# A change to a kernel

A Trainium2 kernel in raw Bass. Each change is traced through the code before it is run; then its result is given, and at the end why.

## The kernel

This version passes the check below. Parts that the changes do not touch are left out, as marked.

~~~python
from contextlib import ExitStack, contextmanager
import numpy as np
import concourse.bass as bass
from concourse import mybir
F32 = mybir.dt.float32
F16 = mybir.dt.float16
BF16 = mybir.dt.bfloat16
I32 = mybir.dt.int32
ALU = mybir.AluOpType
ACT = mybir.ActivationFunctionType
AX = mybir.AxisListType
ds = bass.ds
P = 128
D = 128
BIG = 3.0e38
LN_EPS = 1e-05
class Chain:
    def __init__(self, eng, sem, done=0):
        self.eng, self.sem, self.done, self.offset = eng, sem, done, 0
    def link(self, ins):
        ins.then_inc(self.sem, 1)
        self.done += 1
        self.eng.wait_ge(self.sem, self.offset + self.done)
    def mark(self, ins):
        ins.then_inc(self.sem, 1)
        self.done += 1
    def settle(self):
        self.eng.wait_ge(self.sem, self.offset + self.done)
    def enter(self, i, steps):
        self.offset, self.first, self.steps = i * steps, self.done, steps
# ... lines 31 to 33 left out
def flat(ap):
    return ap.rearrange("p a b -> p (a b)")
def over_last(ap, n):
    return ap.unsqueeze(2).to_broadcast([ap.shape[0], ap.shape[1], n])
def over_mid(ap, n):
    return ap.unsqueeze(1).to_broadcast([ap.shape[0], n, ap.shape[1]])
# ... lines 40 to 42 left out
def signal(nc, name):
    num = turn.pop(0)
    handle = nc.alloc_semaphore(name=name, num=num)
    yield handle
    nc.gpsimd.sem_clear(handle)
    nc.release_semaphore(handle)
    turn.append(num)
def free(eng, *sems, by=1):
    for sem in sems:
# ... lines 52 to 54 left out
        self.N, self.E = nodes, edges
        self.NT = -(-nodes // P)
        self.NP = self.NT * P
        self.EP = max(p for p in range(1, P + 1) if edges % p == 0 and (edges // p) % 4 == 0)
        self.ET = edges // self.EP
        most = (edges + self.NT * (P - 1)) // P
# ... lines 61 to 64 left out
        self.row = sb(f"{name}_row", [P, s.T], I32)
# ... lines 66 to 88 left out
        def _(dve):
            chain = Chain(dve, k.s_const)
            dve.wait_ge(k.s_iota, 4)
            chain.link(dve.tensor_scalar(k.upto[:, :], k.ident[:, :], 0.0, -1.0, ALU.is_le, ALU.mult))
            chain.link(dve.tensor_scalar(k.ident[:, :], k.ident[:, :], 0.0, None, ALU.is_equal))
            chain.link(dve.memset(k.ones16[:, :], 1.0))
            chain.link(dve.memset(k.zeros16[:, :], 0.0))
            chain.link(dve.memset(k.ones[:, :], 1.0))
def bucket_edges(nc, k, order, key_d, node_d, type_d, name, refine):
    s = k.s
    T, NT, EP, ET = s.T, s.NT, s.EP, s.ET
    CH = 500
    NCH = NT * ET // CH
    half = NCH // 4
# ... lines 103 to 105 left out
        def sb(n, shape, dt):
            return ctx.enter_context(nc.sbuf_tensor(f"{name}_{n}", shape, dt))
        def sem(n):
            return ctx.enter_context(signal(nc, f"{name}_{n}"))
# ... lines 110 to 113 left out
        low = sb("low", [EP, ET], I32)
        bucket = sb("bucket", [EP, ET], F16)
        U = sb("U", [EP, ET], F32)
        W = sb("W", [EP, ET], F32)
# ... lines 118 to 120 left out
        outer = ExitStack()
# ... lines 122 to 136 left out
            s_in = sem("s_in")
# ... lines 138 to 141 left out
            s_out = sem("s_out")
# ... lines 143 to 223 left out
        PER, SETS = 4, 4
# ... lines 225 to 229 left out
        s_w = [sem(f"s_w{h}") for h in range(SETS)]
# ... lines 231 to 308 left out
def sort_tiles(nc, k, order):
    s = k.s
    T = s.T
    B = -(-T // P)
# ... lines 313 to 315 left out
    with ExitStack() as ctx:
        def sb(n, shape, dt):
            return ctx.enter_context(nc.sbuf_tensor(f"st_{n}", shape, dt))
        def sem(n):
            return ctx.enter_context(signal(nc, f"st_{n}"))
# ... lines 321 to 333 left out
        s_d, s_key = sem("s_d"), sem("s_key")
        s_bc, s_less, s_rank, s_hot, s_mv, s_out = (pair_of(n) for n in (
            "s_bc", "s_less", "s_rank", "s_hot", "s_mv", "s_out"))
# ... lines 337 to 346 left out
        with nc.Block() as block:
            @block.vector
            def _(dve):
                c = Chain(dve, s_d)
                U, W = k.pair[:, :, 0], k.pair[:, :, 1]
# ... lines 352 to 367 left out
                def spread(i, h):
                    dve.wait_ge(s_rank[h], i + 2)
                    dve.wait_ge(s_mv[h], i + 1)
                    dve.tensor_tensor(hot[:, h, :, :], over_mid(k.iota[:, :], G),
                                      over_last(k.psum[:, 4 + h, 0:G], P), ALU.is_equal).then_inc(s_hot[h], 1)
# ... lines 373 to 429 left out
        s_tr, s_rows, s_flags, s_back, s_cuts, s_d2 = (
            sem(n) for n in ("s_tr", "s_rows", "s_flags", "s_back", "s_cuts", "s_d2"))
        s_wide, s_oh, s_w, s_ohs, s_ws = (pair_of(n) for n in ("s_wide", "s_oh", "s_w", "s_ohs", "s_ws"))
        rows = sb("rows", [P, B, P], F32)
# ... lines 434 to 510 left out
class Kit:
    def __init__(self, nc, ctx, s):
        self.s = s
        def sb(n, shape, dt):
            return ctx.enter_context(nc.sbuf_tensor(n, shape, dt))
        self.sb = sb
        self.iota = sb("iota", [P, P], F32)
        self.iota16 = sb("iota16", [P, s.T], F16)
        self.iota_p = sb("iota_p", [P, 1], F32)
        self.ident = sb("ident", [P, P], F32)
        self.upto = sb("upto", [P, P], F16)
        self.ones16 = sb("ones16", [P, P], F16)
        self.zeros16 = sb("zeros16", [P, P], F16)
        self.ones = sb("ones", [P, P], F32)
        self.psum = ctx.enter_context(nc.psum_tensor("psum", [P, 8, 512], F32))
# ... lines 526 to 535 left out
            def _(pe):
                for c in range(chunks):
                    if c >= 8:
                        pe.wait_ge(s_taken[c % 2], (c - 8) // 2 + 1)
                    produce(pe, c, c % 8).then_inc(s_full, 1)
            @block.scalar
            def _(act):
                for c in range(0, chunks, 2):
                    act.wait_ge(s_full, c + 1)
                    take(lambda dst, src: act.activation(dst, src, ACT.Copy), c, c % 8).then_inc(s_taken[0], 1)
            @block.vector
            def _(dve):
                for c in range(1, chunks, 2):
                    dve.wait_ge(s_full, c + 1)
                    take(lambda dst, src: dve.tensor_copy(dst, src), c, c % 8).then_inc(s_taken[1], 1)
def chunked(n, size):
    return [(a, min(size, n - a)) for a in range(0, n, size)]
def transpose_all(nc, k, name, src, dst):
    parts = chunked(k.s.NT, 4)
    def produce(pe, c, bank):
        a, n = parts[c]
        for j in range(n):
            last = pe.transpose(k.psum[:, bank, j * P:(j + 1) * P], src[:, a + j, :], k.ident[:, :])
        return last
    def take(copy, c, bank):
        a, n = parts[c]
        return copy(dst[:, a * P:(a + n) * P], k.psum[:, bank, 0:n * P])
    banked(nc, k, name, len(parts), produce, take)
# ... lines 564 to 571 left out
    def take(copy, c, bank):
        a, n = parts[c]
        return copy(flat(dst[:, a:a + n, :]), k.psum[:, bank, 0:n * P])
# ... lines 575 to 585 left out
    def take(copy, c, bank):
        a, n = parts[c]
        return copy(dst(a, n), k.psum[:, bank, 0:n * width].rearrange("p (a b) -> p a b", b=width))
    banked(nc, k, name, len(parts), produce, take)
def typed_linear(nc, k, name, x_t, w_d, out, silu=False):
# ... lines 591 to 596 left out
        s_w = ctx.enter_context(signal(nc, f"{name}_s_w"))
# ... lines 598 to 603 left out
            def _(sp):
                sp.dma_start(w[:, :, :], w_d.rearrange("t i o -> i t o")).then_inc(s_w, 16)
# ... lines 606 to 625 left out
            def _(act):
                act.wait_ge(s_mm, types)
                if silu:
                    act.activation(xm[:, 0, :], acc, ACT.Sigmoid).then_inc(s_sig, 1)
                else:
                    act.activation(out[:, :], acc, ACT.Copy)
def layer_norm(nc, k, name, x, gain=None, shift=None):
    s = k.s
    NT = s.NT
# ... lines 635 to 639 left out
        s_d = ctx.enter_context(signal(nc, f"{name}_s_d"))
# ... lines 641 to 659 left out
            def _(act):
                act.wait_ge(s_x, 1)
                act.activation(sq[:, :, :], x[:, :, :], ACT.Square).then_inc(s_a, 1)
                act.wait_ge(s_x, 2)
                act.activation(r[:, :], v[:, :], ACT.Sqrt).then_inc(s_a, 1)
GRP = 4
# ... lines 666 to 671 left out
def attend_rows(nc, k, name, order, rows, table, width, score, at, heads, queries, acc, peaks=None):
    s = k.s
    NT = s.NT
# ... lines 675 to 680 left out
    HW = hw + 1
    FW = heads * HW
    SLOTS = TG + 1
# ... lines 684 to 695 left out
    with ExitStack() as ctx:
        def sb(n, shape, dt):
            return ctx.enter_context(nc.sbuf_tensor(f"{name}_{n}", shape, dt))
        def sem(n):
            return ctx.enter_context(signal(nc, f"{name}_{n}"))
# ... lines 701 to 709 left out
        prod = sb("prod", [P, 2, GRP * qw], F32)
        scores = sb("scores", [P, 2, lanes], F32)
# ... lines 712 to 718 left out
        top = sb("top", [P, heads, SLOTS], F32)
# ... lines 720 to 724 left out
        peak = sb("peak", [P, GRP * heads], F32)
# ... lines 726 to 1152 left out
NEG_SLOPE = 0.2
def load_rows(nc, k, name, pairs, fill=()):
    with ExitStack() as ctx:
        s_in = ctx.enter_context(signal(nc, f"{name}_s_in"))
        with nc.Block() as block:
            @block.sync
            def _(sp):
                for dst, src in pairs:
                    sp.dma_start(dst, src).then_inc(s_in, 16)
                sp.wait_ge(s_in, 16 * len(pairs))
            @block.vector
            def _(dve):
                for where, value in fill:
                    dve.memset(where, value)
def row_bcast(vec):
    return vec.unsqueeze(0).to_broadcast([P, vec.shape[0]])
def steps(nc, name, body):
    with ExitStack() as ctx:
        s_d = ctx.enter_context(signal(nc, f"{name}_s_d"))
        with nc.Block() as block:
            @block.vector
            def _(dve):
                body(Chain(dve, s_d).link, dve)
def relation_weights(nc, k, name, w_d, pri_d, out, pri):
    heads, rels, hs = w_d.shape[0], w_d.shape[1], w_d.shape[2]
    with ExitStack() as ctx:
        s_z = ctx.enter_context(signal(nc, f"{name}_s_z"))
        s_in = ctx.enter_context(signal(nc, f"{name}_s_in"))
        s_d = ctx.enter_context(signal(nc, f"{name}_s_d"))
        n_in = 16 * heads * (2 if pri is not None else 1)
        with nc.Block() as block:
            @block.vector
            def _(dve):
                dve.memset(out[:, :, :], 0.0).then_inc(s_z, 1)
                if pri is not None:
                    c = Chain(dve, s_d)
                    dve.wait_ge(s_in, n_in)
                    c.link(dve.tensor_scalar(pri[:, :], pri[:, :], 1.0 / float(np.sqrt(hs)), None, ALU.mult))
                    c.link(dve.tensor_tensor(out[:, :, :], out[:, :, :], over_last(pri[:, :], D), ALU.mult))
            @block.sync
            def _(sp):
                sp.wait_ge(s_z, 1)
                for h in range(heads):
                    at = slice(h * hs, (h + 1) * hs)
# ... lines 1197 to 1200 left out
def relation_table(nc, k, name, k_t, v_t, wk, wv, table):
    s = k.s
    rels = wk.shape[1]
    half = rels // 2
    rows = table.rearrange("(n r) c -> n r c", r=rels)
# ... lines 1206 to 1231 left out
            def _(act):
                for j in range(s.NT):
                    empty(act, j, 0, lambda d, x: act.activation(d, x, ACT.Copy)).then_inc(s_a, 1)
            @block.vector
            def _(dve):
                for j in range(s.NT):
                    empty(dve, j, 1, lambda d, x: dve.tensor_copy(d, x)).then_inc(s_v, 1)
            @block.sync
            def _(sp):
                for j in range(s.NT):
                    sp.wait_ge(s_a, j + 1)
                    sp.wait_ge(s_v, j + 1)
                    sp.dma_start(rows[j * P:(j + 1) * P, :, :], out[:, j % 2, :, :]).then_inc(s_st[j % 2], 16)
                sp.wait_ge(s_st[0], 16 * ((s.NT + 1) // 2))
                sp.wait_ge(s_st[1], 16 * (s.NT // 2))
def store_table(nc, k, name, src, table, fill=()):
    load_rows(nc, k, name, [(table.rearrange("(t p) c -> p t c", p=P), src)], fill)
def graph_transformer(nc, k, l, X, order, W, table):
    s = k.s
    NT, NP = s.NT, s.NP
    heads, rels = W["pri"].shape[1], W["pri"].shape[2]
    FW = D + heads
    n = f"g{l}"
    with ExitStack() as outer:
        def sb(nm, shape, dt, where=outer):
            return where.enter_context(nc.sbuf_tensor(f"{n}_{nm}", shape, dt))
        acc = sb("acc", [P, NT * FW], F32)
        with ExitStack() as ctx:
            q3 = sb("q3", [P, 3, NP], BF16, ctx)
            with ExitStack() as c2:
                x_t = sb("x_t", [P, NP], F32, c2)
# ... lines 1263 to 1306 left out
                def _(act):
                    act.activation(sk[:, :], sk[:, :], ACT.Sigmoid).then_inc(s_sk, 1)
# ... lines 1309 to 1329 left out
def adjacency(nc, k, order, counts):
    s = k.s
    T, NT, NP = s.T, s.NT, s.NP
    RING, BATCH = 4, 16
    rows = counts.rearrange("(t p) c -> t p c", p=P)
    parts = columns_of(NP)
    half = 4 * 512
    acc = flat(k.psum[:, :, :])
    with ExitStack() as ctx:
        def sb(n, shape, dt):
            return ctx.enter_context(nc.sbuf_tensor(f"adj_{n}", shape, dt))
        def sem(n):
            return ctx.enter_context(signal(nc, f"adj_{n}"))
# ... lines 1343 to 1348 left out
        s_wide, s_hot, s_zero, s_tile, s_d = (sem(n) for n in ("s_wide", "s_hot", "s_zero", "s_tile", "s_d"))
# ... lines 1350 to 1353 left out
            def _(pool):
                pool.iota(wide[:, :], [[1, NP]], base=-(NP // 2), channel_multiplier=0,
                          allow_small_or_imprecise_dtypes=True).then_inc(s_wide, 1)
# ... lines 1357 to 1400 left out
            def _(sp):
                for j in range(NT):
                    for h in range(2):
                        sp.wait_ge(s_cum[h], j + 2)
                    sp.dma_start(rows[j], cum[:, j % 3, :]).then_inc(s_st[j % 3], 16)
                for h in range(3):
                    sp.wait_ge(s_st[h], 16 * ((NT + 2 - h) // 3))
def neighbours(nc, k, X, counts, adj_t, total, degree):
    s = k.s
    NT, NP = s.NT, s.NP
    RING = 3
    rows = counts.rearrange("(t p) c -> t p c", p=P)
# ... lines 1413 to 1415 left out
    before = {(side, j): i for i, (side, j, b, _, _) in reversed(list(enumerate(groups))) if b == sides[side][0][0]}
    WB = 4 * 512
    with ExitStack() as ctx:
        def sb(n, shape, dt):
            return ctx.enter_context(nc.sbuf_tensor(f"nb_{n}", shape, dt))
        def sem(n):
            return ctx.enter_context(signal(nc, f"nb_{n}"))
# ... lines 1423 to 1425 left out
        part = sb("part", [P, NT], F32)
        s_in = [sem(f"s_in{q}") for q in range(1 + RING)]
        s_st = [sem(f"s_st{h}") for h in range(2)]
        s_a, s_tr, s_act, s_total, s_d = (sem(n) for n in ("s_a", "s_tr", "s_act", "s_total", "s_d"))
        steps_of = [(side, j) for side in range(2) for j in range(NT)]
        def ends(i):
            side, j = steps_of[i]
            return before[side, j] + len(sides[side])
        def bank_of(g):
            side, _, b, _, _ = groups[g]
# ... lines 1436 to 1438 left out
        with nc.Block() as block:
            @block.sync
            def _(sp):
                def store(i):
                    side, j = steps_of[i]
                    at, n = sides[side][0][1], width(i)
# ... lines 1445 to 1448 left out
                for i, (side, j) in enumerate(steps_of):
                    at, n, q = sides[side][0][1], width(i), i % (RING + 1)
                    if i >= RING + 1:
                        sp.wait_ge(s_a, i - RING + 1)
                    sp.dma_start(cum[:, q, 0:n], rows[j][:, at:at + n]).then_inc(s_in[q], 16)
# ... lines 1454 to 1460 left out
            def _(dve):
                c = Chain(dve, s_d)
                c.link(dve.memset(degree[:, :], 0.0))
                def degrees(i):
                    side, j = steps_of[i]
                    at, n = sides[side][0][1] // P, width(i) // P
                    dve.wait_ge(s_act, ends(i))
                    c.link(dve.tensor_reduce(part[:, at:at + n], flip[:, i % 2, 0:n, :], AX.X, ALU.add))
                    c.link(dve.tensor_tensor(degree[:, at:at + n], degree[:, at:at + n], part[:, at:at + n], ALU.add))
                for i, (side, j) in enumerate(steps_of):
                    q, n = i % (RING + 1), width(i)
                    dve.wait_ge(s_in[q], 16 * (i // (RING + 1) + 1))
                    if i >= 2:
                        dve.wait_ge(s_tr, ends(i - 2))
                    if j == 0:
                        dve.tensor_copy(a[:, i % 2, 0:n], cum[:, q, 0:n]).then_inc(s_a, 1)
                    else:
                        dve.tensor_tensor(a[:, i % 2, 0:n], cum[:, q, 0:n], cum[:, (i - 1) % (RING + 1), 0:n],
                                          ALU.subtract).then_inc(s_a, 1)
# ... lines 1480 to 1486 left out
            def _(pe):
                for g, (side, j, b, at, n) in enumerate(groups):
# ... lines 1489 to 1495 left out
                    if j >= 1:
                        pe.wait_ge(s_act, g - len(sides[side]) + 1)
# ... lines 1498 to 1504 left out
            def _(act):
                for g, (side, j, b, at, n) in enumerate(groups):
                    i = side * NT + j
                    at -= sides[side][0][1]
                    if i >= 2 and g == before[side, j]:
                        act.wait_ge(s_st[i % 2], 16 * (i // 2))
                        act.wait_ge(s_d, 2 * (i - 1) + 1)
                    act.wait_ge(s_tr, g + 1)
                    act.activation(flip[:, i % 2, at // P:(at + n) // P, :],
                                   k.psum[:, bank_of(g), 0:n].rearrange("p (a b) -> p a b", b=P), ACT.Copy).then_inc(s_act, 1)
                    if g == before[1, 0] - 1:
                        act.activation(total[:, 0:WB], flat(k.psum[:, 0:4, :]), ACT.Copy).then_inc(s_total, 1)
def sage(nc, k, X, W, adj, adj_t):
    s = k.s
    NT = s.NT
    with ExitStack() as outer:
        def sb(nm, shape, dt, where=outer):
            return where.enter_context(nc.sbuf_tensor(f"sage_{nm}", shape, dt))
# ... lines 1523 to 1526 left out
        x_t = sb("x_t", [P, s.NP], F32)
# ... lines 1528 to 1530 left out
        bias = sb("bias", [P, 2, D], F32)
# ... lines 1532 to 1539 left out
        def finish(link, dve):
# ... lines 1541 to 1556 left out
class Stream:
    def __init__(self, nc, ctx, name, matrix, ring):
        self.rows = matrix.rearrange("(t p) c -> t p c", p=P)
        self.ring, self.asked, self.n = ring, 0, matrix.shape[0] // P
        self.parts = len(columns_of(matrix.shape[1]))
        self.buf = ctx.enter_context(nc.sbuf_tensor(f"{name}_buf", [P, ring, matrix.shape[1]], F32))
        self.s_in = [ctx.enter_context(signal(nc, f"{name}_in{q}")) for q in range(ring)]
        self.s_used = ctx.enter_context(signal(nc, f"{name}_used"))
    def ask(self, sp):
        g = self.asked
        self.asked += 1
        if g >= self.ring:
            sp.wait_ge(self.s_used, self.parts * (g - self.ring + 1))
        sp.dma_start(self.buf[:, g % self.ring, :], self.rows[g % self.n]).then_inc(self.s_in[g % self.ring], 16)
# ... lines 1571 to 1573 left out
        def _(sp):
            for q in range(stream.ring):
                stream.ask(sp)
def dense_sum(nc, k, name, r, rounds, M, stream, out_t):
    s = k.s
    NT, NP = s.NT, s.NP
    parts = columns_of(NP)
    done = len(parts) * ((r + 1) * NT - 1)
    with nc.Block() as block:
        @block.sync
        def _(sp):
            while stream.asked < min((r + 1) * NT + stream.ring, rounds * NT):
                stream.ask(sp)
        @block.tensor
        def _(pe):
            for j in range(NT):
                g = r * NT + j
                q = g % stream.ring
                pe.wait_ge(stream.s_in[q], 16 * (g // stream.ring + 1))
                for b, at, n in parts:
                    pe.matmul(k.psum[:, b, 0:n], M[:, j, :], stream.buf[:, q, at:at + n],
                              start=j == 0, stop=j == NT - 1).then_inc(stream.s_used, 1)
        @block.scalar
        def _(act):
            for b, at, n in parts:
                if b % 2 == 0:
                    act.wait_ge(stream.s_used, done + b + 1)
                    act.activation(out_t[:, at:at + n], k.psum[:, b, 0:n], ACT.Copy)
        @block.vector
        def _(dve):
            for b, at, n in parts:
                if b % 2 == 1:
                    dve.wait_ge(stream.s_used, done + b + 1)
                    dve.tensor_copy(out_t[:, at:at + n], k.psum[:, b, 0:n])
def gated_graph(nc, k, X, W, adj_t):
    s = k.s
    NT, NP = s.NT, s.NP
    rounds = W["weight"].shape[0]
    with ExitStack() as outer:
        def sb(nm, shape, dt, where=outer):
            return where.enter_context(nc.sbuf_tensor(f"ggn_{nm}", shape, dt))
# ... lines 1615 to 1617 left out
        bias = sb("bias", [P, 7, D], F32)
        H = sb("H", [P, NT, D], F32)
        h_t = sb("h_t", [P, NP], F32)
# ... lines 1621 to 1646 left out
def gru(nc, k, n, H, h_t, a_t, wt, bias):
    s = k.s
    parts = chunked(s.NT, 4)
    with ExitStack() as ctx:
        def sb(nm, shape, dt):
            return ctx.enter_context(nc.sbuf_tensor(f"{n}_{nm}", shape, dt))
        g = sb("gates", [P, 2, 4, 4, D], F32)
        t = sb("t", [P, 2, 4, D], F32)
        s_mm, s_g, s_rz, s_n, s_tanh, s_d = (ctx.enter_context(signal(nc, f"{n}_{x}"))
                                             for x in ("s_mm", "s_g", "s_rz", "s_n", "s_tanh", "s_d"))
        with nc.Block() as block:
            @block.tensor
            def _(pe):
                for c, (a, m) in enumerate(parts):
                    if c >= 2:
                        pe.wait_ge(s_g, c - 1)
                    for j in range(m):
                        bank = 4 * (c % 2) + j
# ... lines 1665 to 1671 left out
            def _(act):
                for c, (a, m) in enumerate(parts):
                    act.wait_ge(s_g, c + 1)
                    rz = g[:, c % 2, 0:m, 0:2, :]
                    act.activation(rz, rz, ACT.Sigmoid).then_inc(s_rz, 1)
                    act.wait_ge(s_n, c + 1)
                    act.activation(t[:, c % 2, 0:m, :], t[:, c % 2, 0:m, :], ACT.Tanh).then_inc(s_tanh, 1)
            @block.vector
            def _(dve):
                ch = Chain(dve, s_d)
                brow = bias[:, 0:3, :]
                for c, (a, m) in enumerate(parts):
# ... lines 1684 to 1693 left out
                    dve.tensor_tensor(tt, tt, g[:, c % 2, 0:m, 2, :], ALU.add).then_inc(s_n, 1)
# ... lines 1695 to 1699 left out
def gat(nc, k, n, in_t, ws, heads, width, att_src, att_dst, order, table, out):
    s = k.s
    NT = s.NT
    row = width + heads
    hw = width // heads
    with ExitStack() as outer:
        def sb(nm, shape, dt, where=outer):
            return where.enter_context(nc.sbuf_tensor(f"{n}_{nm}", shape, dt))
        peaks = sb("peaks", [P, NT * heads], F32)
        own = sb("own", [P, NT * heads], F32)
        to = sb("to", [P, NT, heads], F32)
        acc = sb("acc", [P, NT * row], F32)
        with ExitStack() as ctx:
            h = sb("h", [P, NT, row], F32, ctx)
            att = sb("att", [P, 2, width], F32, ctx)
            prod = sb("prod", [P, NT, width], F32, ctx)
# ... lines 1716 to 1729 left out
        with ExitStack() as ctx:
            to3 = sb("to3", [P, 3, NT * heads], BF16, ctx)
            rest = sb("rest", [P, NT * heads], F32, ctx)
            steps(nc, f"{n}_to3", lambda link, dve: split3_steps(
                link, dve, flat(to[:, :, :]), [to3[:, j, :] for j in range(3)], rest[:, :]))
            attend_rows(nc, k, f"{n}_e", order, order.node, table, row, "add", (0, width), heads, to3, acc[:, :], peaks[:, :])
        with ExitStack() as ctx:
            h = sb("h_again", [P, NT, width], F32, ctx)
            both = sb("both", [P, NT * heads], F32, ctx)
            den = sb("den", [P, NT * heads], F32, ctx)
            s_h, s_peak, s_exp, s_d = (ctx.enter_context(signal(nc, f"{n}_{x}")) for x in ("s_h", "s_peak", "s_exp", "s_d"))
            with nc.Block() as block:
                @block.sync
                def _(sp):
                    sp.dma_start(h[:, :, :], table.rearrange("(t p) c -> p t c", p=P)[:, :, 0:width]).then_inc(s_h, 16)
                @block.scalar
                def _(act):
                    act.wait_ge(s_peak, 1)
                    act.activation(peaks[:, :], peaks[:, :], ACT.Exp)
                    act.activation(own[:, :], own[:, :], ACT.Exp).then_inc(s_exp, 1)
                @block.vector
                def _(dve):
                    link = Chain(dve, s_d).link
                    link(dve.tensor_tensor(both[:, :], peaks[:, :], own[:, :], ALU.max))
                    dve.tensor_tensor(peaks[:, :], peaks[:, :], both[:, :], ALU.subtract)
                    dve.tensor_tensor(own[:, :], own[:, :], both[:, :], ALU.subtract).then_inc(s_peak, 1)
                    dve.wait_ge(s_exp, 1)
                    parts = acc[:, :].rearrange("p (t c) -> p t c", c=hw + 1)
                    link(dve.tensor_tensor(den[:, :].unsqueeze(2), parts[:, :, hw:hw + 1], peaks[:, :].unsqueeze(2), ALU.mult))
                    link(dve.tensor_tensor(den[:, :], den[:, :], own[:, :], ALU.add))
                    link(dve.reciprocal(den[:, :], den[:, :]))
                    dve.tensor_tensor(peaks[:, :], peaks[:, :], den[:, :], ALU.mult)
                    link(dve.tensor_tensor(own[:, :], own[:, :], den[:, :], ALU.mult))
                    mine = flat(h[:, :, :]).rearrange("p (t c) -> p t c", c=hw)
                    sums = flat(out[:, :, :]).rearrange("p (t c) -> p t c", c=hw)
                    dve.tensor_tensor(sums, parts[:, :, 0:hw], over_last(peaks[:, :], hw), ALU.mult)
# ... lines 1766 to 1817 stand in the diff
    full = s.N // P
    left = s.N - full * P
    with ExitStack() as ctx:
        raw_row = ctx.enter_context(nc.sbuf_tensor("raw_row", [P, s.N], I32))
        raw_col = ctx.enter_context(nc.sbuf_tensor("raw_col", [P, s.NT], I32))
        s_z = ctx.enter_context(signal(nc, "ln_s_z"))
        s_in = ctx.enter_context(signal(nc, "ln_s_in"))
        s_d = ctx.enter_context(signal(nc, "ln_s_d"))
        with nc.Block() as block:
            @block.vector
            def _(dve):
                link = Chain(dve, s_d).link
                dve.memset(X[:, full, :], 0.0)
                dve.memset(raw_col[:, :], -1)
                dve.memset(k.type_row[:, s.N:s.NP], -1.0).then_inc(s_z, 1)
                dve.wait_ge(s_in, 16 * 5)
                link(dve.tensor_copy(k.type_row[:, 0:s.N], raw_row[:, :]))
                link(dve.tensor_copy(k.type_col[:, :], raw_col[:, :]))
            @block.sync
            def _(sp):
                sp.wait_ge(s_z, 1)
                sp.dma_start(X[:, 0:full, :], x[0:full * P, :].rearrange("(t p) c -> p t c", p=P)).then_inc(s_in, 16)
                sp.dma_start(X[0:left, full, :], x[full * P:s.N, :]).then_inc(s_in, 16)
                sp.dma_start(raw_row[:, :], row_bcast(node_type)).then_inc(s_in, 16)
                with nc.allow_non_contiguous_dma("node types by column, once"):
                    sp.dma_start(raw_col[:, 0:full], node_type[0:full * P].rearrange("(t p) -> p t", p=P)).then_inc(s_in, 16)
                    sp.dma_start(raw_col[0:left, full:full + 1], node_type[full * P:s.N].unsqueeze(1)).then_inc(s_in, 16)
def store_nodes(nc, k, X, out):
    s = k.s
    full = s.N // P
    left = s.N - full * P
    with signal(nc, "s_out") as s_out, nc.Block() as block:
        @block.sync
        def _(sp):
            sp.dma_start(out[0:full * P, :].rearrange("(t p) c -> p t c", p=P), X[:, 0:full, :]).then_inc(s_out, 16)
            sp.dma_start(out[full * P:s.N, :], X[0:left, full, :]).then_inc(s_out, 16)
            sp.wait_ge(s_out, 32)
def group(arrays, prefix):
    return {n[len(prefix):]: a for n, a in arrays.items() if n.startswith(prefix)}
def gnn_program(nc, a, out):
    s = Shapes(a["x"].shape[0], a["src"].shape[0])
    turn[:] = range(FIRST_SEMAPHORE, LAST_SEMAPHORE + 1)
    def dram(n, shape):
        return nc.dram_tensor(n, shape, F32, kind="Internal").ap()
    w1 = group(a, "L0_gnn_")
    rels = w1["pri"].shape[2]
    gat_w = group(a, "L3_gnn_")
    heads, f1 = gat_w["att_src1"].shape[0], gat_w["W1"].shape[1]
    with ExitStack() as ctx:
        k = Kit(nc, ctx, s)
        k.type_col = k.sb("type_col", [P, s.NT], F32)
        X = k.sb("X", [P, s.NT, D], F32)
        by_dst = Edges(k.sb, nc, s, "by_dst", True)
        constants(nc, k)
        with nc.sbuf_tensor("pair", [P, s.T, 2], F16) as pair:
            k.pair = pair
            bucket_edges(nc, k, by_dst, a["dst"], a["src"], a["edge_type_8"], "bd", True)
            sort_tiles(nc, k, by_dst)
        adj, adj_t = dram("adjacency", [s.NP, s.NP]), dram("adjacency_t", [s.NP, s.NP])
        adjacency(nc, k, by_dst, adj)
        with nc.sbuf_tensor("type_row", [P, s.NP], F32) as type_row, nc.sbuf_tensor("X0", [P, s.NT, D], F32) as X0:
            k.type_row = type_row
            load_nodes(nc, k, a["x"], a["node_type_8"], X)
            steps(nc, "keep", lambda link, dve: link(dve.tensor_copy(X0[:, :, :], X[:, :, :])))
            table = dram("relation_table", [s.NP * rels, 2 * D])
            for l in range(w1["Wk"].shape[0]):
                graph_transformer(nc, k, l, X, by_dst, w1, table)
            with nc.sbuf_tensor("e_t", [P, s.NP], F32) as e_t, nc.sbuf_tensor("wff", [P, 2, D], F32) as wff:
                load_rows(nc, k, "ff_ld", [(wff[:, 0, :], w1["Wff"]), (wff[:, 1, :], row_bcast(w1["bff"]))])
                transpose_all(nc, k, "ff_t", X, e_t)
                linear(nc, k, "ff", [e_t], [wff[:, 0, :]], D, lambda t, m: X[:, t:t + m, :])
                def residual(link, dve):
                    link(dve.tensor_tensor(X[:, :, :], X[:, :, :], over_mid(wff[:, 1, :], s.NT), ALU.add))
                    link(dve.tensor_tensor(X[:, :, :], X[:, :, :], X0[:, :, :], ALU.add))
                steps(nc, "ff_r", residual)
# ... lines 1893 to 1900 stand in the diff
    from concourse.bass_utils import run_bass_kernel_spmd
    nc = bacc.Bacc("TRN2", target_bir_lowering=False, num_devices=1)
    arrays, aps = {}, {}
    for name, value in inputs.items():
        arrays[f"in_{name}"] = np.ascontiguousarray(value)
        aps[name] = nc.dram_tensor(f"in_{name}", arrays[f"in_{name}"].shape,
                                   mybir.dt.from_np(arrays[f"in_{name}"].dtype), kind="ExternalInput").ap()
    nodes, features = inputs["x"].shape
    out = nc.dram_tensor("out", [nodes, features], F32, kind="ExternalOutput").ap()
    gnn_program(nc, aps, out)
    result = run_bass_kernel_spmd(nc, [arrays], core_ids=[0])
    return result.results[0]["out"]
~~~

## The check

Each version is built for the chip and then run in the instruction-level simulator with its race detector on. The run must end, and the outputs must be finite and agree with the reference within bounds. A version can fail by a data race, a semaphore race, a deadlock, NaN or inf, wrong values, a read of memory that it has not written, or a refusal by the build. The simulator fills memory that was never written with NaN and refuses most reads of bytes that still belong to an earlier tile.

## Change 1, to the kernel above

~~~diff
--- before.py
+++ after.py
@@ -1766,52 +1766,278 @@
                     dve.wait_ge(s_h, 16)
                     link(dve.tensor_tensor(mine, mine, over_last(own[:, :], hw), ALU.mult))
                     link(dve.tensor_tensor(sums, sums, mine, ALU.add))
-def attention_network(nc, k, X, order, W, table1, table2):
+def dense_attention(nc, k, X, h, counts, bias_d):
+    s = k.s
+    NT, NP = s.NT, s.NP
+    PER = 5
+    B, WB, C = NT // PER, PER * P, D + 1
+    N = B * NT
+    RING, LOADS, BUF = 36, 8, 3
+    FOUND, ACROSS, BEST, SPREAD, TAKE = 18, 18, 20, 21, 22
+    rows = counts.rearrange("(t p) c -> t p c", p=P)
+    src, dst = h[:, :, 0], h[:, :, 1]
+    with ExitStack() as ctx:
+        def sb(n, shape, dt=F32):
+            return ctx.enter_context(nc.sbuf_tensor(f"gd_{n}", shape, dt))
+        def sem(n):
+            return ctx.enter_context(signal(nc, f"gd_{n}"))
+        ring = sb("ring", [P, RING, WB])
+        most = sb("most", [P, 2, WB])
+        row_a = sb("row_a", [P, 2, WB])
+        row_b = sb("row_b", [P, 2, WB])
+        low = sb("low", [P, BUF, WB])
+        power = sb("power", [P, BUF, WB])
+        grown = sb("grown", [P, BUF, WB])
+        w = sb("w", [P, BUF, WB])
+        bias = sb("bias", [P, D])
+        ends = sb("ends", [P, 2])
+        far = sb("far", [2, 1])
+        lim = sb("lim", [P, 2])
+        span = sb("span", [P, 2])
+        unit = sb("unit", [P, NT])
+        slow = sb("slow", [P, NT])
+        top = sb("top", [P, PER])
+        peak = sb("peak", [P, PER])
+        shift = sb("shift", [P, 2, PER])
+        part = sb("part", [P, PER])
+        s_in = [sem(f"s_in{q}") for q in range(LOADS)]
+        s_bias, s_ends, s_far, s_lim, s_slow, s_most, s_across, s_shift, s_rows, s_row, s_low, s_power, s_grown, s_w, \
+            s_out, s_free, s_d = (sem(n) for n in (
+                "s_bias", "s_ends", "s_far", "s_lim", "s_slow", "s_most", "s_across", "s_shift", "s_rows", "s_row",
+                "s_low", "s_power", "s_grown", "s_w", "s_out", "s_free", "s_d"))
+        def found(t):
+            return min(NT, -(-(t + 1) * NT // FOUND))
+        with nc.Block() as block:
+            @block.sync
+            def _(sp):
+                sp.dma_start(bias[:, :], row_bcast(bias_d)).then_inc(s_bias, 16)
+                for g in range(N):
+                    b, t = divmod(g, NT)
+                    if g >= LOADS:
+                        sp.wait_ge(s_in[g % LOADS], 16 * (g // LOADS))
+                    if g >= RING:
+                        sp.wait_ge(s_w, g - RING + 1)
+                    sp.dma_start(ring[:, g % RING, :], rows[t][:, b * WB:(b + 1) * WB]).then_inc(s_in[g % LOADS], 16)
+            @block.vector
+            def _(dve):
+                c = Chain(dve, s_d)
+                def find(b, t):
+                    g = b * NT + t
+                    slot, to = ring[:, g % RING, :], most[:, b % 2, :]
+                    dve.wait_ge(s_in[g % LOADS], 16 * (g // LOADS + 1))
+                    if t // PER == b:
+                        own = slot[:, (t % PER) * P:(t % PER + 1) * P]
+                        c.link(dve.tensor_tensor(own, own, k.ident[:, :], ALU.add))
+                    if t == 0:
+                        last = dve.tensor_scalar(to, slot, unit[:, t:t + 1], None, ALU.min)
+                    else:
+                        c.settle()
+                        last = dve.scalar_tensor_tensor(to, slot, unit[:, t:t + 1], to, ALU.min, ALU.max)
+                    if t < NT - 1:
+                        c.mark(last)
+                    else:
+                        last.then_inc(s_most, 1)
+                def shifts(b):
+                    mine = dst[:, b * PER:(b + 1) * PER]
+                    dve.wait_ge(s_across, b + 1)
+                    c.link(dve.tensor_reduce(top[:, :], flat(k.psum[:, 4:6, :])[:, 0:WB].rearrange("p (u c) -> p u c", c=P),
+                                             AX.X, ALU.max))
+                    c.link(dve.tensor_scalar(top[:, :], top[:, :], span[:, 0:1], lim[:, 1:2], ALU.mult, ALU.subtract))
+                    c.link(dve.tensor_tensor(top[:, :], top[:, :], mine, ALU.add))
+                    c.link(dve.scalar_tensor_tensor(peak[:, :], top[:, :], NEG_SLOPE, top[:, :], ALU.mult, ALU.max))
+                    dve.tensor_tensor(shift[:, 0, :], mine, peak[:, :], ALU.subtract).then_inc(s_shift, 1)
+                    dve.scalar_tensor_tensor(shift[:, 1, :], mine, NEG_SLOPE, peak[:, :], ALU.mult, ALU.subtract)\
+                        .then_inc(s_shift, 1)
+                def powers(g):
+                    b, t = divmod(g, NT)
+                    dve.wait_ge(s_low, g + 1)
+                    dve.wait_ge(s_row, 2 * b + 2)
+                    if g >= BUF:
+                        dve.wait_ge(s_grown, g - BUF + 1)
+                    dve.scalar_tensor_tensor(power[:, g % BUF, :], row_a[:, b % 2, :], h[:, t, 0:1], low[:, g % BUF, :],
+                                             ALU.add, ALU.max).then_inc(s_power, 1)
+                def weights(g):
+                    dve.wait_ge(s_grown, g + 1)
+                    if g >= BUF:
+                        dve.wait_ge(s_out, g - BUF + 1)
+                    dve.scalar_tensor_tensor(w[:, g % BUF, :], grown[:, g % BUF, :], BIG, ring[:, g % RING, :],
+                                             ALU.min, ALU.mult).then_inc(s_w, 1)
+                def divide(b):
+                    dve.wait_ge(s_out, (b + 1) * NT)
+                    for o, n in ((0, 3), (1, 2)):
+                        sums = k.psum[:, 2 * (b % 2) + o, 0:n * C].rearrange("p (u c) -> p u c", c=C)
+                        c.link(dve.reciprocal(part[:, 3 * o:3 * o + n].unsqueeze(2), sums[:, :, D:C]))
+                        for u in range(n):
+                            at = 3 * o + u
+                            last = dve.scalar_tensor_tensor(X[:, b * PER + at, :], sums[:, u, 0:D], part[:, at:at + 1],
+                                                            X[:, b * PER + at, :], ALU.mult, ALU.add)
+                    last.then_inc(s_free, 1)
+                c.link(dve.tensor_reduce(ends[:, 0:1], src, AX.X, ALU.max))
+                c.link(dve.tensor_reduce(ends[:, 1:2], src, AX.X, ALU.min))
+                dve.tensor_scalar(ends[:, 1:2], ends[:, 1:2], -1.0, None, ALU.mult).then_inc(s_ends, 1)
+                dve.tensor_scalar(slow[:, :], src, NEG_SLOPE, None, ALU.mult).then_inc(s_slow, 1)
+                dve.memset(h[:, :, D + 2:D + 3], 1.0).then_inc(s_slow, 1)
+                dve.wait_ge(s_across, 1)
+                dve.tensor_reduce(far[:, :], k.psum[0:2, 4, 0:P], AX.X, ALU.max).then_inc(s_far, 1)
+                dve.wait_ge(s_bias, 16)
+                c.link(dve.tensor_tensor(X[:, :, :], X[:, :, :], over_mid(bias[:, :], NT), ALU.add))
+                dve.wait_ge(s_lim, 1)
+                c.link(dve.tensor_copy(lim[:, :], k.psum[:, 5, 0:2]))
+                c.link(dve.tensor_tensor(span[:, 0:1], lim[:, 0:1], lim[:, 1:2], ALU.add))
+                c.link(dve.tensor_scalar(span[:, 0:1], span[:, 0:1], 1.0e-30, None, ALU.max))
+                c.link(dve.reciprocal(span[:, 1:2], span[:, 0:1]))
+                c.link(dve.tensor_scalar(unit[:, :], src, lim[:, 1:2], span[:, 1:2], ALU.add, ALU.mult))
+                c.link(dve.tensor_scalar(unit[:, :], unit[:, :], 1.0, None, ALU.min))
+                for t in range(NT):
+                    find(0, t)
+                shifts(0)
+                for b in range(B):
+                    for t in range(NT):
+                        g = b * NT + t
+                        powers(g)
+                        if b + 1 < B:
+                            for at in range(found(t - 1), found(t)):
+                                find(b + 1, at)
+                        if g >= 1:
+                            weights(g - 1)
+                        if t == 2 and b >= 1:
+                            divide(b - 1)
+                        if t == BEST and b + 1 < B:
+                            shifts(b + 1)
+                weights(N - 1)
+                divide(B - 1)
+            @block.tensor
+            def _(pe):
+                def across(b):
+                    pe.wait_ge(s_most, b + 1)
+                    if b >= 1:
+                        pe.wait_ge(s_row, 2 * b)
+                    for u in range(PER):
+                        last = pe.transpose(k.psum[:, 4 + u // 4, (u % 4) * P:(u % 4 + 1) * P],
+                                            most[:, b % 2, u * P:(u + 1) * P], k.ident[:, :])
+                    last.then_inc(s_across, 1)
+                def spread(b):
+                    pe.wait_ge(s_shift, 2 * b + 2)
+                    for side, bank in ((0, 6), (1, 4)):
+                        for u in range(PER):
+                            last = pe.matmul(k.psum[:, bank + u // 4, (u % 4) * P:(u % 4 + 1) * P],
+                                             shift[:, side, u:u + 1].to_broadcast([P, P]), k.ident[:, :],
+                                             start=True, stop=True)
+                    last.then_inc(s_rows, 1)
+                def clear(b):
+                    if b >= 2:
+                        pe.wait_ge(s_free, b - 1)
+                    for o in range(2):
+                        pe.matmul(k.psum[:, 2 * (b % 2) + o, 0:3 * C], k.zeros16[:, :], k.iota16[:, 0:3 * C],
+                                  start=True, stop=False, skip_group_check=True)
+                def product(g):
+                    b, t = divmod(g, NT)
+                    pe.wait_ge(s_w, g + 1)
+                    for u in range(PER):
+                        last = pe.matmul(k.psum[:, 2 * (b % 2) + u // 3, (u % 3) * C:(u % 3 + 1) * C],
+                                         w[:, g % BUF, u * P:(u + 1) * P], h[:, t, 2:D + 3],
+                                         start=False, stop=t == NT - 1, skip_group_check=True)
+                    last.then_inc(s_out, 1)
+                pe.wait_ge(s_ends, 1)
+                pe.transpose(k.psum[0:2, 4, 0:P], ends[:, :], k.ident[:, :]).then_inc(s_across, 1)
+                pe.wait_ge(s_far, 1)
+                pe.matmul(k.psum[:, 5, 0:2], far[:, :].to_broadcast([2, P]), k.ident[0:2, 0:2],
+                          start=True, stop=True).then_inc(s_lim, 1)
+                across(0)
+                spread(0)
+                pe.wait_ge(s_slow, 2)
+                for b in range(B):
+                    clear(b)
+                    for t in range(NT):
+                        if b + 1 < B and t == ACROSS:
+                            across(b + 1)
+                        if b + 1 < B and t == SPREAD:
+                            spread(b + 1)
+                        product(b * NT + t)
+            @block.scalar
+            def _(act):
+                def take(b):
+                    act.wait_ge(s_rows, b + 1)
+                    if b >= 2:
+                        act.wait_ge(s_power, (b - 1) * NT)
+                    for bank, row in ((6, row_a), (4, row_b)):
+                        act.activation(row[:, b % 2, :], flat(k.psum[:, bank:bank + 2, :])[:, 0:WB], ACT.Copy)\
+                            .then_inc(s_row, 1)
+                def lows(g):
+                    b, t = divmod(g, NT)
+                    act.wait_ge(s_row, 2 * b + 2)
+                    if g >= BUF:
+                        act.wait_ge(s_power, g - BUF + 1)
+                    act.activation(low[:, g % BUF, :], row_b[:, b % 2, :], ACT.Identity,
+                                   bias=slow[:, t:t + 1]).then_inc(s_low, 1)
+                def grow(g):
+                    act.wait_ge(s_power, g + 1)
+                    if g >= BUF:
+                        act.wait_ge(s_w, g - BUF + 1)
+                    act.activation(grown[:, g % BUF, :], power[:, g % BUF, :], ACT.Exp).then_inc(s_grown, 1)
+                act.wait_ge(s_slow, 1)
+                take(0)
+                lows(0)
+                lows(1)
+                for b in range(B):
+                    for t in range(NT):
+                        g = b * NT + t
+                        grow(g)
+                        if b + 1 < B and t == TAKE:
+                            take(b + 1)
+                        if g + 2 < N:
+                            lows(g + 2)
+def attention_network(nc, k, X, order, W, table1, adj_t):
     s = k.s
     NT, NP = s.NT, s.NP
     f1 = W["W1"].shape[1]
     with ExitStack() as outer:
-        def sb(nm, shape, dt, where=outer):
-            return where.enter_context(nc.sbuf_tensor(f"gat_{nm}", shape, dt))
-        wrow = sb("wrow", [P, 2, f1], F32)
-        o1 = sb("o1", [P, NT, f1], F32)
-        x_t = flat(o1[:, :, :])[:, 0:NP]
-        load_rows(nc, k, "gat_ld", [(wrow[:, 0, :], W["W1"])])
-        transpose_all(nc, k, "gat_xt", X, x_t)
-        gat(nc, k, "ga", [x_t], [wrow[:, 0, :]], W["att_src1"].shape[0], f1,
-            W["att_src1"].rearrange("h c -> (h c)"), W["att_dst1"].rearrange("h c -> (h c)"), order, table1, o1)
-        h_t = sb("h_t", [P, 2, NP], F32)
-        with ExitStack() as ctx:
-            b1 = sb("b1", [P, f1], F32, ctx)
-            neg = sb("neg", [P, NT, f1], F32, ctx)
-            load_rows(nc, k, "gat_lb", [(b1[:, :], row_bcast(W["b1"])),
-                                        (wrow[:, :, 0:D], W["W2"].rearrange("(a p) c -> p a c", p=P))])
-            s_n, s_e, s_d = (ctx.enter_context(signal(nc, f"gat_{x}")) for x in ("s_n", "s_e", "s_d"))
-            with nc.Block() as block:
-                @block.vector
-                def _(dve):
-                    link = Chain(dve, s_d).link
-                    link(dve.tensor_tensor(o1[:, :, :], o1[:, :, :], over_mid(b1[:, :], NT), ALU.add))
-                    dve.tensor_scalar(neg[:, :, :], o1[:, :, :], 0.0, None, ALU.min).then_inc(s_n, 1)
-                    link(dve.tensor_scalar(o1[:, :, :], o1[:, :, :], 0.0, None, ALU.max))
-                    dve.wait_ge(s_e, 1)
-                    link(dve.tensor_scalar(neg[:, :, :], neg[:, :, :], -1.0, None, ALU.add))
-                    link(dve.tensor_tensor(o1[:, :, :], o1[:, :, :], neg[:, :, :], ALU.add))
-                @block.scalar
-                def _(act):
-                    act.wait_ge(s_n, 1)
-                    act.activation(neg[:, :, :], neg[:, :, :], ACT.Exp).then_inc(s_e, 1)
-            for half in range(2):
-                transpose_all(nc, k, f"gat_ot{half}", o1[:, :, half * D:(half + 1) * D], h_t[:, half, :])
-        o2 = sb("o2", [P, NT, D], F32)
-        gat(nc, k, "gb", [h_t[:, 0, :], h_t[:, 1, :]], [wrow[:, 0, 0:D], wrow[:, 1, 0:D]], 1, D,
-            W["att_src2"].rearrange("h c -> (h c)"), W["att_dst2"].rearrange("h c -> (h c)"), order, table2, o2)
-        b2 = sb("b2", [P, D], F32)
-        load_rows(nc, k, "gat_lb2", [(b2[:, :], row_bcast(W["b2"]))])
-        def finish(link, dve):
-            link(dve.tensor_tensor(X[:, :, :], X[:, :, :], o2[:, :, :], ALU.add))
-            link(dve.tensor_tensor(X[:, :, :], X[:, :, :], over_mid(b2[:, :], NT), ALU.add))
-        steps(nc, "gat_fin", finish)
+        h2 = outer.enter_context(nc.sbuf_tensor("gat_h2", [P, NT, D + 3], F32))
+        with ExitStack() as inner:
+            def sb(nm, shape, dt, where=inner):
+                return where.enter_context(nc.sbuf_tensor(f"gat_{nm}", shape, dt))
+            wrow = sb("wrow", [P, f1], F32)
+            o1 = sb("o1", [P, NT, f1], F32)
+            x_t = flat(o1[:, :, :])[:, 0:NP]
+            load_rows(nc, k, "gat_ld", [(wrow[:, :], W["W1"])])
+            transpose_all(nc, k, "gat_xt", X, x_t)
+            gat(nc, k, "ga", [x_t], [wrow[:, :]], W["att_src1"].shape[0], f1,
+                W["att_src1"].rearrange("h c -> (h c)"), W["att_dst1"].rearrange("h c -> (h c)"), order, table1, o1)
+            w2 = sb("w2", [P, 2, D + 2], F32)
+            att = sb("att2", [P, 2, D], F32)
+            h_t = sb("h_t", [P, 2, NP], F32)
+            with ExitStack() as ctx:
+                b1 = sb("b1", [P, f1], F32, ctx)
+                neg = sb("neg", [P, NT, f1], F32, ctx)
+                prod = sb("prod2", [P, 2, D], F32, ctx)
+                with nc.allow_non_contiguous_dma("columns beside two scores"):
+                    load_rows(nc, k, "gat_lb", [(b1[:, :], row_bcast(W["b1"])),
+                                                (w2[:, :, 2:D + 2], W["W2"].rearrange("(a p) c -> p a c", p=P)),
+                                                (att[:, 0, :], row_bcast(W["att_src2"].rearrange("h c -> (h c)"))),
+                                                (att[:, 1, :], row_bcast(W["att_dst2"].rearrange("h c -> (h c)")))])
+                s_n, s_e, s_d = (ctx.enter_context(signal(nc, f"gat_{x}")) for x in ("s_n", "s_e", "s_d"))
+                with nc.Block() as block:
+                    @block.vector
+                    def _(dve):
+                        link = Chain(dve, s_d).link
+                        link(dve.tensor_tensor(o1[:, :, :], o1[:, :, :], over_mid(b1[:, :], NT), ALU.add))
+                        dve.tensor_scalar(neg[:, :, :], o1[:, :, :], 0.0, None, ALU.min).then_inc(s_n, 1)
+                        link(dve.tensor_scalar(o1[:, :, :], o1[:, :, :], 0.0, None, ALU.max))
+                        for side in range(2):
+                            link(dve.tensor_tensor(prod[:, :, :], w2[:, :, 2:D + 2], over_mid(att[:, side, :], 2), ALU.mult))
+                            link(dve.tensor_reduce(w2[:, :, side], prod[:, :, :], AX.X, ALU.add))
+                        dve.wait_ge(s_e, 1)
+                        link(dve.tensor_scalar(neg[:, :, :], neg[:, :, :], -1.0, None, ALU.add))
+                        link(dve.tensor_tensor(o1[:, :, :], o1[:, :, :], neg[:, :, :], ALU.add))
+                    @block.scalar
+                    def _(act):
+                        act.wait_ge(s_n, 1)
+                        act.activation(neg[:, :, :], neg[:, :, :], ACT.Exp).then_inc(s_e, 1)
+                for half in range(2):
+                    transpose_all(nc, k, f"gat_ot{half}", o1[:, :, half * D:(half + 1) * D], h_t[:, half, :])
+            linear(nc, k, "gat_h2", [h_t[:, 0, :], h_t[:, 1, :]], [w2[:, 0, :], w2[:, 1, :]], D + 2,
+                   lambda a, m: h2[:, a:a + m, 0:D + 2])
+        dense_attention(nc, k, X, h2, adj_t, W["b2"])
     layer_norm(nc, k, "gat_ln", X)
 def load_nodes(nc, k, x, node_type, X):
     s = k.s
@@ -1893,8 +2119,7 @@
         layer_norm(nc, k, "ff_ln", X)
         sage(nc, k, X, group(a, "L1_gnn_"), adj, adj_t)
         gated_graph(nc, k, X, group(a, "L2_gnn_"), adj_t)
-        attention_network(nc, k, X, by_dst, gat_w, dram("gat_table1", [s.NP, f1 + heads]),
-                          dram("gat_table2", [s.NP, D + 1]))
+        attention_network(nc, k, X, by_dst, gat_w, dram("gat_table1", [s.NP, f1 + heads]), adj_t)
         store_nodes(nc, k, X, out)
 def kernel(**inputs):
     import concourse.bacc as bacc
~~~

### Trace

1. Hunks in order.
 - New `dense_attention`. It touches PSUM banks 0 to 3 (sums), 4-5 (transposes, limits, row_b) and 6-7 (row_a). In SBUF it touches `ring` of 36 slots, `most`/`row_a`/`row_b` of 2, `low`/`power`/`grown`/`w` of 3, and small columns. It uses eight `s_in` and seventeen other semaphores.
 - `attention_network` keeps the first `gat`, then builds `w2` [P,2,130] and `h2` [P,NT,131] through `linear`, and calls the new function with `adj_t`.
 - The caller drops `gat_table2` and passes `adj_t`.

2. Sizes. `PER = 5`, with `TAKE = 22` as a step inside a block, fits NT = 25, so B = 5, WB = 640, C = 129, N = 125. The exact NT lies in left-out input shapes. Large buffers per partition: ring 36*2560 = 92160 bytes, most and both rows 3*5120 = 15360, four triple buffers 4*7680 = 30720. With X (12800) and h2 (13100) this is about 164 KB plus Kit and edges, not near the limit as far as it can be formed.

3. Who writes h2? Columns 0:130 come from `linear`, with w2 columns 0 and 1 made by the linked multiply and reduce, and 2:130 loaded by DMA. Column 130 comes from `dve.memset(h[:, :, D + 2:D + 3], 1.0).then_inc(s_slow, 1)`. The PE reads 2:131 only after `pe.wait_ge(s_slow, 2)`. All written before read. The 130-wide chunking inside `linear` is left out.

4. Are the ring loads live? Load g waits for `s_w >= g - 35`, so weights(g-36) must be done. At block b, step t, DVE finds entries up to found(t)-1 of block b+1, which is load 25(b+1)+found(t)-1. It needs weights up to 25b+found(t)-12, and DVE has issued weights up to 25b+t-2. The condition is found(t) <= t+10. found(0) = 2, found(9) = 14, found(17) = 25 against 27. It holds. Each `s_in[q]` has one load in flight, by `sp.wait_ge(s_in[g % LOADS], 16 * (g // LOADS))`.

5. The start sequence on banks 4 and 5. DVE writes `ends` and raises s_ends. PE runs `pe.transpose(k.psum[0:2, 4, 0:P], ends[:, :], ...).then_inc(s_across, 1)`, so s_across = 1. DVE passes `dve.wait_ge(s_across, 1)`, reduces into `far`, and raises s_far. PE multiplies far by the identity into bank 5 and raises s_lim. out[m,n] = far[n], so every partition gets max and -min. K = 2 on both operands; legal. DVE copies `lim` and links it. These handshakes close.

6. Now across and shifts for b = 0. DVE runs find(0,0) to find(0,24), and the last raises s_most to 1. PE's `across(0)` passes `pe.wait_ge(s_most, b + 1)`, issues five transposes into bank 4 (u = 0..3) and bank 5 (u = 4), and the last does `last.then_inc(s_across, 1)`. That makes s_across 2, because the transpose of step 5 already gave 1.

7. What does `shifts(0)` wait for? `dve.wait_ge(s_across, b + 1)` with b = 0 asks for 1. That value has stood since step 5, and DVE itself already observed it. Nothing holds DVE back. Its next instruction is the `tensor_reduce` of `flat(k.psum[:, 4:6, :])[:, 0:WB]`. Is there another edge from across(0) to this read? Between the last find and it DVE waits for s_most by no means, and s_lim, s_bias and s_in all predate across(0). PE's next semaphore, s_rows, goes to ACT. No edge exists.

8. So after the last find, PE writes banks 4-5 while DVE reads them on the same partitions, unordered. The PSUM page of the Trainium skill also names TensorE write with VectorE read in one bank and quadrant as a collision. The read can take the limits and old data instead of the transposed maxima.

9. Does it repeat? For b = 1, shifts(1) waits for 2, which across(0) supplied, while across(1) gives 3. Again one short. Every block is affected, so the write after it is likewise unordered: the early reduce of shifts(0) can precede or overlap across(0). The wait is not ambiguous in its increments, since one engine raises s_across in order; the fault is in the data order rather than in the semaphore.

10. Other PE handshakes. `spread(b)` waits for `s_shift` 2b+2, which follows the linked reduce, and across(b) waited for `s_row` 2b, so take(b-1) left banks 4 to 7. `clear(b)` waits for `s_free` b-1, so divide(b-2) is done. Products of block b use the other bank pair from divide(b-1). The clearing matmul with `start=True` zeroes three 129-wide groups in each bank, and later products carry `start=False`; it clears bits once per bank. It reads iota16 up to column 387, which needs s.T at least 387; the edge count is not printed.

11. ACT. take(b+1) sits at t = 22 after PE's spread at 21 and DVE's shifts at 20, and lows(g+2) first needs the new rows at t = 23. `low` reuse waits for s_power g-2, `power` reuse for s_grown, `grown` reuse for s_w, `w` reuse for s_out. No cycle: PE's across at t = 18 needs finds finished at t = 17 and the rows of the earlier take(b).

12. Numerics. The argument is max(dst+src, 0.2(dst+src)) minus peak, and overflowing exponents of non-neighbours are clipped by `BIG` before multiplying by zero. The identity added in find supplies the self edge, so the denominator should be positive when peak is right.

13. Weighing. The shared s_across count is off by one for all shifts, beginning with shifts(0), on every schedule unordered. A wrong peak would mostly cancel in the division, so the values might even survive, but the race detector sees an unordered PE write and DVE read of banks 4-5 first. No build refusal was established; the column count of iota16 remains an open item. The forecast is a data race at shifts(0).

Verdict before the run: it fails with a data race (chance of passing: 4 in 100).

### Result

The version failed with a data race.

~~~text
PsumBankConflict: PSUM bank conflict (core 0): PE WRITE(psum) and the earlier DVE READ(psum) both use PSUM bank 4, partitions 0-31, and nothing orders them: the earlier instruction is DVE instruction #6865 and engine PE is only synchronized with DVE instructions through #6864.
Prior Instruction I-29811 : DVE TensorReduce wait:S[gd_s_across]>=1 out=[dt.float32@gd_top_set:[[5, 128], [1, 5]]] in=[dt.float32@psum_set+2048:[[4096, 128], [128, 5], [1, 128]]] op=AluOpType.max axis=AxisListType.X  update:S[gd_s_d]++1
Current Instruction I-31127 :  PE Matmult wait:S[gd_s_most]>=1 out=[dt.float32@psum_set+2048:[[4096, 128], [1, 128]]] in=[dt.float32@ident_set:[[128, 128], [1, 128]], dt.float32@gd_most_set:[[1280, 128], [1, 128]]] start_tensor_calc=True stop_tensor_calc=True is_transpose=True tile_size=(128, 128) tile_position=(0, 0) 
~~~

## Trying a fix

Trace step 7 found this fault. The message's `gd_s_across` >= 1 on the DVE TensorReduce is the wait of `shifts(0)`; its PE Matmult waiting for `gd_s_most` >= 1 is the first bank 4 transpose of `across(0)`. Each wait in `shifts` must count one more.

~~~diff
--- before.py
+++ after.py
@@ -1840,5 +1840,5 @@
                 def shifts(b):
                     mine = dst[:, b * PER:(b + 1) * PER]
-                    dve.wait_ge(s_across, b + 1)
+                    dve.wait_ge(s_across, b + 2)
                     c.link(dve.tensor_reduce(top[:, :], flat(k.psum[:, 4:6, :])[:, 0:WB].rearrange("p (u c) -> p u c", c=P),
                                              AX.X, ALU.max))
~~~

The transpose of `ends` gives one count and `across(0)` to `across(b)` give b + 1, so b + 2 puts every reduce after its transposes. It also keeps `shift` until `spread(b - 1)` has read it. The last wait asks for 6, which is the total. `across(b + 1)` stands at t = 18 and `shifts(b + 1)` at t = 20, so no cycle appears. Left-out helpers and value bounds remain the risk. Chance of passing: 87 in 100.

The patched version passed the check.

The pass confirms that the count b + 2 orders each reduction after its own transposes, and that the left-out helpers and value bounds named as a risk hold for the check; the patched version was not run on a chip. The patch cures the fault. It gives up no part of the change and no overlap that was safe. The printed lines show no other wait on `s_across` to mend, since the start-up wait for 1 is right.

## Why change 1 failed

The deciding rule comes from the message and from the Trainium skill's page on PSUM: accesses to one bank and quadrant by two engines must be ordered. No earlier wait protected these lines, which the change adds in place of the second `gat`. A chip would be harmed too: that page says a collision raises an error and gives colliding readers mostly wrong data, and an early read without overlap would take old contents.

The trace in hindsight. The forecast was right, and by the real cause. Steps 6 and 7 decided it, and step 8 named the bank conflict; these hold. Recounted: 138240 bytes of large buffers plus 12800 and 13100 give 164140; found(0) = 2, found(9) = 14 and found(17) = 25 stay within t + 10.

The chunking inside `linear` (step 3) and the width of `iota16`, at least 387 columns (step 10), rested on unprinted lines or shapes. The pass of the patched version settles both for the check. The remarks of steps 12 and 13 on values and cancelling were not tested on the failing version, whose run ended at the conflict.

To carry over. When one semaphore serves both a start-up handshake and a per-block loop, list every increment before the loop and recount each wait's threshold. A wait for a count that the same engine has already waited for on that semaphore, with no clear or decrement in between, adds no new order.
